# A change to a kernel

A Trainium2 kernel in raw Bass. Each change is traced through the code before it is run; then its result is given, and at the end why.

## The inputs

From the reference program:

~~~python
kernel_name = 'mk_xattn_seq_d1_seqx_r4_1aaac0'
~~~

The reference program's inputs, by name, type and shape:

~~~text
x: float32 [2, 512, 1024]
ctx_4096: float32 [2, 1024, 1024]
mask_BxS2_bf1: bool [2, 1024]
L0_xattn_Wq: float32 [1024, 1024]
L0_xattn_Wout: float32 [1024, 1024]
L0_xattn_ln_gamma: float32 [1024]
L0_xattn_ln_beta: float32 [1024]
~~~

## The kernel

This version passes the check below.

~~~python
import numpy as np
import concourse.bass as bass
from concourse import mybir
F32 = mybir.dt.float32
F32R = mybir.dt.float32r
BF16 = mybir.dt.bfloat16
U8 = mybir.dt.uint8
ALU = mybir.AluOpType
ACT = mybir.ActivationFunctionType
BATCH, S, HID = 2, 512, 1024
T = 1024
HD = 32
P = 128
HPG = P // HD
GROUPS = HID // P
STEPS = GROUPS * BATCH
TOK = BATCH * S
TOK_TILES = TOK // P
KCH = HID // P
TT = T // P
ST = S // P
RING = 4
BIAS = 3 * HD
ROWS = BIAS + 2
SCALE = float(HD) ** -0.5
EPS = 1e-5
BIG = 3.0e38
POOL_TILES = (0, 1, 2, 4, 5, 6)
ADDS = len(POOL_TILES) - 1
SUM_SLOT = 1
DVE_T = 32
M_ITEMS = HPG * ST
EARLY = ST
def keys(a):
    return [("keys", a, 0)]
def maxima(a, *items):
    return [("max", a, i) for i in items]
def bias(a):
    return [("bias", a, 0)]
FIRST_STEP = [
    (keys(1), []),
    ([], []),
    ([], []),
    (maxima(1, 0), maxima(1, 1, 2)),
    (maxima(1, 3), maxima(1, 4, 5)),
    (maxima(1, 6), keys(2) + maxima(1, 7)),
    (maxima(1, 8, 9), maxima(1, 10, 11)),
    (maxima(1, 12, 13), maxima(1, 14, 15) + maxima(2, 0) + bias(1) + maxima(2, 1, 2, 3)),
]
STEP = [
    ([], keys(2)),
    (maxima(1, 4), maxima(1, 5, 6)),
    ([], maxima(1, 7, 8)),
    ([], maxima(1, 9, 10)),
    (maxima(1, 11), maxima(1, 12, 13)),
    ([], maxima(1, 14, 15)),
    (maxima(2, 0), bias(1) + maxima(2, 1)),
    ([], maxima(2, 2, 3)),
]
SUMS_AT = (2, 3)
def is_first(n):
    return isinstance(n, int) and n == 0
def items_of(n):
    return [tuple([i for i in part if n + i[1] < STEPS] for part in slot) for slot in (FIRST_STEP if n == 0 else STEP)]
def flat(items):
    return [i for slot in items for part in slot for i in part]
def vector_items(items):
    return sum(i[0] != "bias" for i in flat(items))
WITH_GROUP = [[("wq", 1)], [("wq", 2)]]
for _g, (_i, _k) in enumerate([(0, 4), (4, 3), (7, 3), (10, 3), (13, 3)]):
    WITH_GROUP.append([("wq", _g + 3)] + [("max", _i + k) for k in range(_k)])
WITH_GROUP.append([("bias", 0)])
ORDER = [("wq", 0), ("keys", 0)] + [i for items in WITH_GROUP for i in items]
BUFFER = {item: at % 2 for at, item in enumerate(ORDER)}
FIRST_PARITY = len(ORDER) % 2
BEFORE = 1 + M_ITEMS
BEFORE_1 = BEFORE + vector_items(FIRST_STEP)
PER_STEP = vector_items(STEP)
STEP_PARITY = (FIRST_PARITY + len(flat(FIRST_STEP))) % 2
def vector_freed(n):
    return BEFORE_1 + PER_STEP * (n - 1)
def build(nc, x, ctx, mask, wq, wout, gamma, beta, out):
    def sb(name, shape, dt):
        return nc.alloc_sbuf_tensor(name, shape, dt)
    ident = sb("ident", [P, P], F32)
    ones = sb("ones", [P, HD], F32)
    QA = sb("QA", [P, STEPS, S], F32)
    R = sb("R", [P, RING * HPG * (T + S)], F32R)
    KSZ, QSZ = HPG * T, HPG * S
    q_at = {2: RING * KSZ, 3: RING * KSZ + QSZ, 1: RING * KSZ + 2 * QSZ, 0: RING * KSZ + 3 * QSZ}
    KS = [R[:, r * KSZ:(r + 1) * KSZ].rearrange("p (h t) -> p h t", h=HPG) for r in range(RING)]
    QS = [R[:, q_at[r]:q_at[r] + QSZ].rearrange("p (h s) -> p h s", h=HPG) for r in range(RING)]
    XTh = R[:, KSZ:KSZ + KCH * TOK].rearrange("p (k s) -> p k s", k=KCH)
    XTl = R[:, KSZ + KCH * TOK:KSZ + 2 * KCH * TOK].rearrange("p (k s) -> p k s", k=KCH)
    KTh = sb("KTh", [P, T], F32R)
    KTl = sb("KTl", [P, T], F32R)
    WTh = [R[:, q_at[1]:q_at[1] + HID], KTh[:, :]]
    WTl = [R[:, q_at[1] + HID:q_at[1] + 2 * HID], KTl[:, :]]
    WOh = R[:, 0:KCH * HID].rearrange("p (k s) -> p k s", k=KCH)
    WOl = R[:, KCH * HID:2 * KCH * HID].rearrange("p (k s) -> p k s", k=KCH)
    a0 = 2 * KCH * HID
    AH = [R[:, a0 + q * HID:a0 + (q + 1) * HID].rearrange("p (g n) -> p g n", g=GROUPS) for q in range(2)]
    AL = [R[:, a0 + (2 + q) * HID:a0 + (3 + q) * HID].rearrange("p (g n) -> p g n", g=GROUPS) for q in range(2)]
    C = [sb(f"C{r}", [P, TT, P], F32) for r in range(RING)]
    YT = [C[3][:, 4 * i:4 * i + 4, :].rearrange("p a c -> p (a c)") for i in range(2)]
    PR = sb("PR", [P, RING, HPG, S], F32)
    XS = PR[:, :, :, :].rearrange("p a b c -> p (a b c)").rearrange("p (t c) -> p t c", t=TOK_TILES)
    acc = sb("acc", [P, HPG, S], F32)
    WS = [acc[:, 2 * g:2 * g + 2, :].rearrange("p a b -> p (a b)") for g in range(2)]
    QTh = sb("QTh", [P, S], F32R)
    QTl = sb("QTl", [P, S], F32R)
    rsum = sb("rsum", [P, S], F32)
    rcol = sb("rcol", [P, S // DVE_T], F32)
    BT = sb("BT", [2 * HPG, S], F32R)
    maskadd = sb("maskadd", [P, BATCH, T], BF16)
    maskrow = rsum[:, :].bitcast(U8).rearrange("p (b t) -> p b t", b=BATCH)
    mx = sb("mx", [P, 2, M_ITEMS], F32)
    mxh = sb("mxh", [P, 2, M_ITEMS], F32R)
    MM = sb("MM", [P, (ST - 1) * 2 * HPG + P], F32)
    onesrow = QA[0:2, STEPS // 2:STEPS // 2 + 8, :]
    aux = sb("aux", [P, P], F32)
    auxm = sb("auxm", [P, P], U8)
    cols = sb("cols", [P, P], F32)
    stats = sb("stats", [P, TOK_TILES, 2, 6], F32)
    mv = sb("mv", [P, TOK_TILES, 2], F32)
    veps = sb("veps", [P, TOK_TILES], F32)
    sd = sb("sd", [P, TOK_TILES], F32)
    rstd = sb("rstd", [P, TOK_TILES], F32)
    newt = sb("newt", [P, TOK_TILES], F32)
    nmr = sb("nmr", [P, TOK_TILES], F32)
    GAM, BET, MSK = 0, 32, 64
    MX = [nc.alloc_psum_tensor(f"MX{i}", [P, T], F32) for i in range(2)]
    SX = [nc.alloc_psum_tensor(f"SX{i}", [P, S], F32) for i in range(2)]
    PV = nc.alloc_psum_tensor("PV", [P, S], F32)
    SM = nc.alloc_psum_tensor("SM", [P, S], F32)
    QP = [PV, SM]
    sem = nc.alloc_semaphore
    const_done = sem("const_done")
    aux_in, aux_ready, aux_t, cols_ready = sem("aux_in"), sem("aux_ready"), sem("aux_t"), sem("cols_ready")
    maskrow_in, mask_ready = sem("maskrow_in"), sem("mask_ready")
    onesrow_ready, onesrow_in = sem("onesrow_ready"), sem("onesrow_in")
    x_in = [sem(f"x_in{t}") for t in range(TOK_TILES)]
    chain = sem("chain")
    var_ready, sd_ready, norm_ready, xn_ready = sem("var_ready"), sem("sd_ready"), sem("norm_ready"), sem("xn_ready")
    xt_ready, y_ready, xt_split = sem("xt_ready"), sem("y_ready"), sem("xt_split")
    w_in = [sem(f"w_in{g}") for g in range(2)]
    wt_ready, wt_hi, wt_lo, q_done, q_copied = sem("wt_ready"), sem("wt_hi"), sem("wt_lo"), sem("q_done"), sem("q_copied")
    c_in = [sem(f"c_in{r}") for r in range(RING)]
    kt_ready, kt_hi, kt_lo, qt_hi, qt_lo = sem("kt_ready"), sem("kt_hi"), sem("kt_lo"), sem("qt_hi"), sem("qt_lo")
    stack_in = [sem(f"stack_in{h}") for h in range(HPG)]
    m_ready, mx_freed, mm_ready, bt_ready, bt_done = (
        sem("m_ready"), sem("mx_freed"), sem("mm_ready"), sem("bt_ready"), sem("bt_done"))
    bias_in = [sem(f"bias_in{h}") for h in range(HPG)]
    sums_turned, recip_ready = sem("sums_turned"), sem("recip_ready")
    scores_ready, exp_done, tile_used, pool_used = sem("scores_ready"), sem("exp_done"), sem("tile_used"), sem("pool_used")
    gate = sem("gate")
    pv_done, pv_copied, sums_done, rsum_done, attn_done = (
        sem("pv_done"), sem("pv_copied"), sem("sums_done"), sem("rsum_done"), sem("attn_done"))
    wo_in = [sem(f"wo_in{g}") for g in range(2)]
    wo_ready, wo_hi, wo_lo = sem("wo_ready"), sem("wo_hi"), sem("wo_lo")
    xr_in = [sem(f"xr_in{q}") for q in range(2)]
    ah_done, al_done, o_ready, o_added = sem("ah_done"), sem("al_done"), sem("o_ready"), sem("o_added")
    out_in = [sem(f"out_in{q}") for q in range(2)]
    ctx_v = ctx.rearrange("b (t p) (g c) -> p b t g c", p=P, c=P)
    xt_v = x.rearrange("b (t p) c -> p (b t) c", p=P)
    out_v = out.rearrange("b (t p) c -> p (b t) c", p=P)
    wq_v = wq.rearrange("(g p) c -> p g c", p=P)
    wo_v = wout.rearrange("(g p) c -> p g c", p=P)
    QAt = QA[:, :, :].rearrange("p (g b) s -> p g (b s)", b=BATCH)
    LOOPS = STEPS // RING - 1
    APART = range(LOOPS * RING + 1, STEPS)
    with nc.Block() as block:
        @block.sync
        def _(sp):
            def load_values(r, b, g):
                sp.dma_start(C[r][:, :, :], ctx_v[:, b, :, bass.ds(g, 1), :].rearrange("p t a c -> p t (a c)")).then_inc(c_in[r], 16)
            def load_wq(par, g):
                sp.dma_start(WS[par], wq_v[:, bass.ds(g, 1), :].rearrange("p a c -> p (a c)")).then_inc(w_in[par], 16)
            for t in range(ST):
                sp.dma_start(XS[:, t, :], xt_v[:, t, :]).then_inc(x_in[t], 16)
            load_values(0, 0, 0)
            load_wq(0, 0)
            for t in range(ST, TOK_TILES):
                sp.dma_start(XS[:, t, :], xt_v[:, t, :]).then_inc(x_in[t], 16)
            load_wq(1, 1)
            load_values(1, 1, 0)
            load_values(2, 0, 1)
            def key_stack(n, u):
                r = u % RING
                sp.wait_ge(kt_hi, n + 1)
                sp.wait_ge(kt_lo, n + 1)
                for h in range(HPG):
                    own = slice(h * HD, (h + 1) * HD)
                    sp.dma_start(KS[r][0:HD, h, :].bitcast(F32), KTh[own, :].bitcast(F32)).then_inc(stack_in[h], 16)
                    sp.dma_start(KS[r][HD:2 * HD, h, :].bitcast(F32), KTl[own, :].bitcast(F32)).then_inc(stack_in[h], 16)
                    sp.dma_start(KS[r][2 * HD:3 * HD, h, :].bitcast(F32), KTh[own, :].bitcast(F32)).then_inc(stack_in[h], 16)
            def query_stack(n, u):
                r = u % RING
                sp.wait_ge(qt_hi, n + 1)
                sp.wait_ge(qt_lo, n + 1)
                for h in range(HPG):
                    own = slice(h * HD, (h + 1) * HD)
                    sp.dma_start(QS[r][0:HD, h, :].bitcast(F32), QTh[own, :].bitcast(F32)).then_inc(stack_in[h], 16)
                    sp.dma_start(QS[r][HD:2 * HD, h, :].bitcast(F32), QTh[own, :].bitcast(F32)).then_inc(stack_in[h], 16)
                    sp.dma_start(QS[r][2 * HD:3 * HD, h, :].bitcast(F32), QTl[own, :].bitcast(F32)).then_inc(stack_in[h], 16)
            def bias_rows(n, u):
                r = u % RING
                sp.wait_ge(bt_done, n + 1)
                for h in range(HPG):
                    sp.dma_start(QS[r][BIAS:ROWS, h, :].bitcast(F32), BT[2 * h:2 * h + 2, :].bitcast(F32)).then_inc(bias_in[h], 16)
            def next_wq(par, g):
                sp.wait_ge(wt_ready, g + 1)
                load_wq(par, g + 2)
            key_stack(0, 0)
            sp.wait_ge(onesrow_ready, 1)
            sp.dma_start(KS[0][BIAS:ROWS, :, :].rearrange("p h t -> p (h t)").bitcast(F32),
                         onesrow.rearrange("p n s -> p (n s)")).then_inc(onesrow_in, 16)
            next_wq(0, 0)
            next_wq(1, 1)
            query_stack(0, 0)
            with sp.Fori(1, GROUPS // 2 - 1) as i:
                for g in range(2):
                    next_wq(g, 2 * i + g)
            sp.wait_ge(q_done, BATCH * (GROUPS - 1))
            query_stack(1, 1)
            bias_rows(0, 0)
            sp.wait_ge(q_done, BATCH * GROUPS)
            key_stack(1, 1)
            sp.wait_ge(onesrow_in, 16)
            for r in range(1, RING):
                sp.dma_start(KS[r][BIAS:ROWS, :, :].bitcast(F32), KS[0][BIAS:ROWS, :, :].bitcast(F32)).then_inc(onesrow_in, 16)
            load_values(3, 1, 1)
            key_stack(2, 2)
            query_stack(2, 2)
            bias_rows(1, 1)
            def step(n, u, g, values, stacks, bias):
                if values:
                    sp.wait_ge(pv_done, n)
                    load_values((u + 3) % RING, (u + 3) % BATCH, g)
                if stacks:
                    key_stack(n + 2, u + 2)
                    query_stack(n + 2, u + 2)
                if bias:
                    bias_rows(n + 1, u + 1)
            with sp.Fori(0, LOOPS) as j:
                for u in range(1, RING + 1):
                    step(RING * j + u, u, 2 * j + (u + 3) // BATCH, True, True, True)
            for n in APART:
                step(n, n % RING, (n + 3) // BATCH, n + 3 < STEPS, n + 2 < STEPS, n + 1 < STEPS)
            sp.wait_ge(sums_done, STEPS)
            for g in range(2):
                sp.dma_start(WS[g], wo_v[:, g, :]).then_inc(wo_in[g], 16)
            for q in range(2):
                sp.dma_start(XS[:, q, :], xt_v[:, q, :]).then_inc(xr_in[q], 16)
            with sp.Fori(0, GROUPS // 2 - 1) as i:
                for g in range(2):
                    sp.wait_ge(wo_ready, 2 * i + g + 1)
                    sp.dma_start(WS[g], wo_v[:, bass.ds(2 * i + g + 2, 1), :].rearrange("p a c -> p (a c)")).then_inc(wo_in[g], 16)
            def store(t, q):
                sp.wait_ge(o_added, 2 * t + 2)
                sp.dma_start(out_v[:, bass.ds(t, 1), :].rearrange("p a c -> p (a c)"), XS[:, 2 + q, :]).then_inc(out_in[q], 16)
            with sp.Fori(0, TOK_TILES // 2 - 1) as i:
                for q in range(2):
                    t = 2 * i + q
                    store(t, q)
                    sp.dma_start(XS[:, q, :], xt_v[:, bass.ds(t + 2, 1), :].rearrange("p a c -> p (a c)")).then_inc(xr_in[q], 16)
            for q in range(2):
                store(TOK_TILES - 2 + q, q)
            for q in range(2):
                sp.wait_ge(out_in[q], 16 * TOK_TILES // 2)
        @block.gpsimd
        def _(pool):
            pool.sem_inc(attn_done, 1)
            nc.gpsimd.memset(aux[:, :], 0.0).then_inc(const_done, 1)
            nc.gpsimd.memset(ident[:, :], 0.0).then_inc(const_done, 1)
            nc.gpsimd.memset(ones[:, :], 1.0).then_inc(const_done, 1)
            pool.wait_ge(const_done, 3)
            nc.gpsimd.affine_select(out=ident[:, :], in_=ident[:, :], compare_op=ALU.not_equal, fill=1.0,
                                    base=0, pattern=[[-1, P]], channel_multiplier=1).then_inc(const_done, 1)
            pool.dma_start(maskrow, mask.rearrange("b t -> (b t)").partition_broadcast(P).rearrange("p (b t) -> p b t", b=BATCH)).then_inc(maskrow_in, 16)
            nc.gpsimd.memset(MM[:, :], 0.0).then_inc(const_done, 1)
            nc.gpsimd.memset(onesrow, 1.0).then_inc(onesrow_ready, 1)
            pool.sem_inc(pool_used, ADDS)
            def normalise(n):
                pool.wait_ge(pv_copied, n + 1)
                pool.wait_ge(rsum_done, n + 1)
                pool.sem_inc(gate, 1)
                at = QA[:, bass.ds(n, 1), :].rearrange("p a s -> p (a s)")
                nc.gpsimd.tensor_tensor(at, at, rsum[:, :], ALU.mult).then_inc(attn_done, 1)
            def add_probs(n, k):
                first, tt = POOL_TILES[0], POOL_TILES[k + 1]
                if is_first(n) and k == 0:
                    pass
                elif k == 0:
                    pool.wait_ge(sums_done, n)
                else:
                    pool.wait_ge(pool_used, ADDS * n + ADDS + k)
                pool.wait_ge(exp_done, 2 + TT * HPG * n + HPG * (tt + 1))
                a = PR[:, first % RING, :, :] if k == 0 else acc[:, :, :]
                nc.gpsimd.tensor_tensor(acc[:, :, :], a, PR[:, tt % RING, :, :], ALU.add).then_inc(pool_used, 1)
            def step(n):
                for k in range(ADDS):
                    add_probs(n, k)
                if not is_first(n):
                    normalise(n - 1)
            step(0)
            with pool.Fori(0, LOOPS) as j:
                for u in range(1, RING + 1):
                    step(RING * j + u)
            for n in APART:
                step(n)
            normalise(STEPS - 1)
        @block.scalar
        def _(act):
            act.wait_ge(const_done, 1)
            act.dma_start(aux[GAM:GAM + KCH, :], gamma.rearrange("(k p) -> k p", p=P)).then_inc(aux_in, 16)
            act.dma_start(aux[BET:BET + KCH, :], beta.rearrange("(k p) -> k p", p=P)).then_inc(aux_in, 16)
            act.dma_start(auxm[MSK:MSK + BATCH * TT, :], mask.rearrange("b (t p) -> (b t) p", p=P)).then_inc(aux_in, 16)
            def deviations(b):
                act.wait_ge(var_ready, b + 1)
                ts = slice(b * ST, (b + 1) * ST)
                nc.scalar.activation(sd[:, ts], veps[:, ts], ACT.Sqrt).then_inc(sd_ready, 1)
            def normalised(b):
                act.wait_ge(norm_ready, b + 1)
                for t in range(b * ST, (b + 1) * ST):
                    nc.scalar.activation(XS[:, t, :], XS[:, t, :], ACT.Identity, scale=rstd[:, t:t + 1],
                                         bias=nmr[:, t:t + 1]).then_inc(xn_ready, 1)
            def scaled(i):
                k = i % KCH
                act.wait_ge(xt_ready, i + 1)
                if i >= 2:
                    act.wait_ge(xt_split, i - 1)
                nc.scalar.activation(YT[i % 2], SX[i % 2][:, :], ACT.Identity, scale=cols[:, GAM + k:GAM + k + 1],
                                     bias=cols[:, BET + k:BET + k + 1]).then_inc(y_ready, 1)
            def key_high(n, par):
                act.wait_ge(kt_ready, n + 1)
                if not is_first(n):
                    for h in range(HPG):
                        act.wait_ge(stack_in[h], 96 * n)
                nc.scalar.activation(KTh[:, :], MX[par][:, :], ACT.Copy).then_inc(kt_hi, 1)
            deviations(0)
            normalised(0)
            key_high(0, BUFFER["keys", 0])
            act.wait_ge(cols_ready, 1)
            for i in range(KCH // 2):
                scaled(i)
            deviations(1)
            for i in range(KCH // 2, KCH):
                scaled(i)
            normalised(1)
            for i in range(KCH, 2 * KCH):
                scaled(i)
            def wt_high(g):
                act.wait_ge(wt_ready, g + 1)
                nc.scalar.activation(WTh[g % 2], MX[BUFFER["wq", g]][:, :], ACT.Copy).then_inc(wt_hi, 1)
            def q_copy(g):
                for b in range(BATCH):
                    act.wait_ge(q_done, BATCH * g + b + 1)
                    nc.scalar.activation(QA[:, bass.ds(BATCH * g + b, 1), :].rearrange("p a s -> p (a s)"),
                                         QP[b][:, :], ACT.Copy).then_inc(q_copied, 1)
            act.sem_inc(q_copied, 2)
            act.wait_ge(onesrow_in, 16)
            wt_high(0)
            for h in range(HPG):
                act.wait_ge(stack_in[h], 3 * 16)
            for g in range(GROUPS):
                if g + 1 < GROUPS:
                    if g >= 1:
                        act.wait_ge(q_done, BATCH * g)
                    wt_high(g + 1)
                q_copy(g)
            def bias_copy(n, par):
                act.wait_ge(bt_ready, n + 1)
                if not is_first(n):
                    for h in range(HPG):
                        act.wait_ge(bias_in[h], 16 * n)
                nc.scalar.activation(BT[:, :], MX[par][0:2 * HPG, 0:S], ACT.Copy).then_inc(bt_done, 1)
            def exps(n, u, tt, pair):
                for h in (2 * pair, 2 * pair + 1):
                    q = TT * HPG * n + HPG * tt + h
                    if h == 0:
                        act.wait_ge(tile_used, TT * n + tt + 1)
                        old, m = (tt - RING, n) if tt >= RING else (tt + RING, n - 1)
                        if old in POOL_TILES:
                            act.wait_ge(pool_used, ADDS * m + ADDS + max(POOL_TILES.index(old), 1))
                    act.wait_ge(scores_ready, q + 1)
                    b = u % BATCH
                    nc.scalar.activation(PR[:, tt % RING, h, :], SX[h % 2][:, :], ACT.Exp, scale=SCALE,
                                         bias=cols[:, MSK + b * TT + tt:MSK + b * TT + tt + 1]).then_inc(exp_done, 1)
            act.sem_inc(exp_done, 2)
            bias_copy(0, BUFFER["bias", 0])
            def pv_copy(n):
                act.wait_ge(pv_done, n + 1)
                nc.scalar.activation(QA[:, bass.ds(n, 1), :].rearrange("p a s -> p (a s)"), PV[:, :], ACT.Copy).then_inc(pv_copied, 1)
            def high_and_bias(n, items, at):
                for kind, a, i in items:
                    if kind == "keys":
                        key_high(n + a, at % 2)
                    if kind == "bias":
                        bias_copy(n + a, at % 2)
                    at += 1
                return at
            def step(n, u, items, at, first=False):
                for tt in range(TT):
                    exps(n, u, tt, 0)
                    if tt == 0 and not first:
                        pv_copy(n - 1)
                    at = high_and_bias(n, items[tt][0], at)
                    exps(n, u, tt, 1)
                    at = high_and_bias(n, items[tt][1], at)
            step(0, 0, FIRST_STEP, FIRST_PARITY, first=True)
            with act.Fori(0, LOOPS) as j:
                for u in range(1, RING + 1):
                    step(RING * j + u, u, STEP, STEP_PARITY)
            for n in APART:
                step(n, n % RING, items_of(n), STEP_PARITY)
            pv_copy(STEPS - 1)
            with act.Fori(0, GROUPS // 2) as i:
                for par in range(2):
                    o = 2 * i + par
                    act.wait_ge(wo_ready, o + 1)
                    nc.scalar.activation(WOh[:, :, bass.ds(o * P, P)], MX[par][:, :].rearrange("p (g n) -> p g n", n=P),
                                         ACT.Copy).then_inc(wo_hi, 1)
        @block.vector
        def _(dve):
            links = [0]
            def link(ins):
                links[0] += 1
                ins.then_inc(chain, 1)
                dve.wait_ge(chain, links[0])
            def statistics(b):
                ts = slice(b * ST, (b + 1) * ST)
                for t in range(b * ST, (b + 1) * ST):
                    dve.wait_ge(x_in[t], 16)
                    for half in range(2):
                        ins = nc.vector.bn_stats(stats[:, t, half, :], XS[:, t, half * 512:(half + 1) * 512])
                link(ins)
                for t in range(b * ST, (b + 1) * ST):
                    ins = nc.vector.bn_aggr(mv[:, t, :], stats[:, t, :, :].rearrange("p a b -> p (a b)"))
                link(ins)
                nc.vector.tensor_scalar(veps[:, ts], mv[:, ts, 1], EPS, None, ALU.add).then_inc(var_ready, 1)
            def norm_factors(b):
                ts = slice(b * ST, (b + 1) * ST)
                dve.wait_ge(sd_ready, b + 1)
                link(nc.vector.reciprocal(rstd[:, ts], sd[:, ts]))
                link(nc.vector.tensor_tensor(newt[:, ts], rstd[:, ts], rstd[:, ts], ALU.mult))
                link(nc.vector.tensor_tensor(newt[:, ts], newt[:, ts], veps[:, ts], ALU.mult))
                link(nc.vector.tensor_scalar(newt[:, ts], newt[:, ts], -0.5, 1.5, ALU.mult, ALU.add))
                link(nc.vector.tensor_tensor(rstd[:, ts], rstd[:, ts], newt[:, ts], ALU.mult))
                nc.vector.scalar_tensor_tensor(nmr[:, ts], mv[:, ts, 0], -1.0, rstd[:, ts], ALU.mult, ALU.mult).then_inc(norm_ready, 1)
            def split_x(i):
                b, k = divmod(i, KCH)
                dst = slice(b * S, (b + 1) * S)
                dve.wait_ge(y_ready, i + 1)
                link(nc.vector.tensor_copy(XTh[:, k, dst], YT[i % 2]))
                nc.vector.tensor_tensor(XTl[:, k, dst], YT[i % 2], XTh[:, k, dst].bitcast(F32), ALU.subtract).then_inc(xt_split, 1)
            def key_low(n, par):
                dve.wait_ge(kt_hi, n + 1)
                nc.vector.tensor_tensor(KTl[:, :], MX[par][:, :], KTh[:, :].bitcast(F32), ALU.subtract).then_inc(kt_lo, 1)
                dve.wait_ge(kt_lo, n + 1)
                dve.sem_inc(mx_freed, 1)
            statistics(0)
            norm_factors(0)
            dve.wait_ge(aux_in, 48)
            dve.wait_ge(const_done, 5)
            nc.vector.tensor_scalar(aux[MSK:MSK + BATCH * TT, :], auxm[MSK:MSK + BATCH * TT, :], BIG, -BIG,
                                    ALU.mult, ALU.add).then_inc(aux_ready, 1)
            dve.wait_ge(aux_t, 1)
            nc.vector.tensor_copy(cols[:, :], SM[:, 0:P]).then_inc(cols_ready, 1)
            key_low(0, BUFFER["keys", 0])
            statistics(1)
            for i in range(KCH // 2):
                split_x(i)
            norm_factors(1)
            for i in range(KCH // 2, 2 * KCH):
                split_x(i)
            dve.wait_ge(maskrow_in, 16)
            for b in range(BATCH):
                ins = nc.vector.tensor_scalar(maskadd[:, b, :], maskrow[:, b, :], BIG, -BIG, ALU.mult, ALU.add)
            link(ins)
            def w_low(g):
                dve.wait_ge(wt_hi, g + 1)
                nc.vector.tensor_tensor(WTl[g % 2], MX[BUFFER["wq", g]][:, :], WTh[g % 2].bitcast(F32), ALU.subtract).then_inc(wt_lo, 1)
            def split_queries(n):
                if not is_first(n):
                    for h in range(HPG):
                        dve.wait_ge(stack_in[h], 96 * n)
                q = QA[:, bass.ds(n, 1), :].rearrange("p a s -> p (a s)")
                nc.vector.tensor_copy(QTh[:, :], q).then_inc(qt_hi, 1)
                dve.wait_ge(qt_hi, n + 1)
                nc.vector.tensor_tensor(QTl[:, :], q, QTh[:, :].bitcast(F32), ALU.subtract).then_inc(qt_lo, 1)
            def maximum(n, u, i, par):
                h, st = divmod(i, ST)
                c = st * HPG + h
                dve.wait_ge(m_ready, M_ITEMS * n + i + 1)
                dve.sem_inc(gate, 1)
                nc.vector.tensor_tensor_reduce(out=MX[par][:, :], in0=MX[par][:, :], in1=maskadd[:, u % BATCH, :], scale=1.0,
                                               scalar=-BIG, op0=ALU.add, op1=ALU.max,
                                               accum_out=mx[:, u % 2, c:c + 1]).then_inc(mx_freed, 1)
            def bias_columns(n, u, freed):
                dve.wait_ge(mx_freed, freed)
                if not is_first(n):
                    dve.wait_ge(bt_ready, n)
                nc.vector.tensor_scalar(mxh[:, u % 2, :], mx[:, u % 2, :], -1.0, None, ALU.mult).then_inc(mm_ready, 1)
                dve.wait_ge(mm_ready, 3 * n + 1)
                hi = mxh[:, u % 2, :].bitcast(F32)
                cols_of = MM[:, 0:ST * 2 * HPG].rearrange("p (s h a) -> p s h a", h=HPG, a=2)
                nc.vector.tensor_copy(cols_of[:, :, :, 0], hi.rearrange("p (s h) -> p s h", h=HPG)).then_inc(mm_ready, 1)
                nc.vector.scalar_tensor_tensor(cols_of[:, :, :, 1], mx[:, u % 2, :].rearrange("p (s h) -> p s h", h=HPG), -1.0,
                                               hi.rearrange("p (s h) -> p s h", h=HPG), ALU.mult, ALU.subtract).then_inc(mm_ready, 1)
            def invert_sums(n, part):
                if part == 0:
                    dve.wait_ge(sums_done, n + 1)
                    dve.wait_ge(attn_done, 1 + n)
                    nc.vector.transpose(rsum[:, :], SM[:, :]).then_inc(sums_turned, 1)
                if part == 1:
                    dve.wait_ge(sums_turned, n + 1)
                    nc.vector.reciprocal(rcol[:, :], rsum[:, :].rearrange("p (b i) -> p b i", i=DVE_T)[:, :, 0]).then_inc(recip_ready, 1)
                if part == 2:
                    dve.wait_ge(recip_ready, n + 1)
                    nc.vector.transpose(rsum[:, :].rearrange("p (b i) -> p b i", i=DVE_T),
                                        rcol[:, :].unsqueeze(2).to_broadcast([P, S // DVE_T, DVE_T])).then_inc(rsum_done, 1)
            w_low(0)
            for g in range(GROUPS):
                if g == 1:
                    dve.wait_ge(q_copied, 2 + 1)
                    split_queries(0)
                for item in WITH_GROUP[g]:
                    if item[0] == "wq":
                        w_low(item[1])
                    if item[0] == "max":
                        maximum(0, 0, item[1], BUFFER[item])
                if g == GROUPS - 2:
                    split_queries(1)
            bias_columns(0, 0, BEFORE)
            def step(n, u, items, at, freed, first=False):
                parts = [] if first else [0, 1, 2]
                for tt in range(TT):
                    for kind, a, i in items[tt][0] + items[tt][1]:
                        if kind == "keys":
                            if a == 2:
                                split_queries(n + a)
                            key_low(n + a, at % 2)
                            freed = freed + 1
                        if kind == "max":
                            maximum(n + a, u + a, i, at % 2)
                            freed = freed + 1
                            if i == M_ITEMS - 1:
                                bias_columns(n + a, u + a, freed)
                        at += 1
                        if parts and tt in SUMS_AT:
                            invert_sums(n - 1, parts.pop(0))
                for part in parts:
                    invert_sums(n - 1, part)
            step(0, 0, FIRST_STEP, FIRST_PARITY, BEFORE, first=True)
            with dve.Fori(0, LOOPS) as j:
                for u in range(1, RING + 1):
                    n = RING * j + u
                    step(n, u, STEP, STEP_PARITY, vector_freed(n))
            for n in APART:
                step(n, n % RING, items_of(n), STEP_PARITY, vector_freed(n))
            for part in range(3):
                invert_sums(STEPS - 1, part)
            dve.sem_inc(wo_lo, 2)
            with dve.Fori(0, GROUPS // 2) as i:
                for par in range(2):
                    o = 2 * i + par
                    dve.wait_ge(wo_hi, o + 1)
                    nc.vector.tensor_tensor(WOl[:, :, bass.ds(o * P, P)], MX[par][:, :].rearrange("p (g n) -> p g n", n=P),
                                            WOh[:, :, bass.ds(o * P, P)].bitcast(F32), ALU.subtract).then_inc(wo_lo, 1)
            dve.wait_ge(attn_done, 1 + STEPS)
            def split_attn(t, q):
                src = QAt[:, :, bass.ds(t * P, P)]
                nc.vector.tensor_copy(AH[q][:, :, :], src).then_inc(ah_done, 1)
                dve.wait_ge(ah_done, t + 1)
                nc.vector.tensor_tensor(AL[q][:, :, :], src, AH[q][:, :, :].bitcast(F32), ALU.subtract).then_inc(al_done, 1)
            def add_residual(t, i, q, stored=True):
                dve.wait_ge(xr_in[q], 16 * (i + 1))
                if stored:
                    dve.wait_ge(out_in[q], 16 * i)
                for half in range(2):
                    dve.wait_ge(o_ready, 2 * t + half + 1)
                    cs = slice(half * 512, (half + 1) * 512)
                    nc.vector.tensor_tensor(XS[:, 2 + q, cs], XS[:, q, cs], MX[q][:, cs], ALU.add).then_inc(o_added, 1)
            split_attn(0, 0)
            split_attn(1, 1)
            for q in range(2):
                add_residual(q, 0, q, stored=False)
                split_attn(q + 2, q)
            with dve.Fori(1, TOK_TILES // 2 - 1) as i:
                for q in range(2):
                    add_residual(2 * i + q, i, q)
                    split_attn(2 * i + q + 2, q)
            for q in range(2):
                add_residual(TOK_TILES - 2 + q, TOK_TILES // 2 - 1, q)
        @block.tensor
        def _(pe):
            pe.wait_ge(const_done, 5)
            def wt_transposes(g):
                pe.wait_ge(w_in[g % 2], 16 * (g // 2 + 1))
                for k in range(KCH):
                    ins = nc.tensor.transpose(MX[BUFFER["wq", g]][:, k * P:(k + 1) * P], WS[g % 2][:, k * P:(k + 1) * P], ident[:, :])
                ins.then_inc(wt_ready, 1)
            def keys_item(n, u, par, loads):
                pe.wait_ge(c_in[u % RING], 16 * loads)
                for t in range(TT):
                    ins = nc.tensor.transpose(MX[par][:, t * P:(t + 1) * P], C[u % RING][:, t, :], ident[:, :])
                ins.then_inc(kt_ready, 1)
            pe.wait_ge(aux_ready, 1)
            nc.tensor.transpose(SM[:, 0:P], aux[:, :], ident[:, :]).then_inc(aux_t, 1)
            keys_item(0, 0, BUFFER["keys", 0], 1)
            def transpose_x(b):
                pe.wait_ge(xn_ready, (b + 1) * ST)
                for k in range(KCH):
                    i = b * KCH + k
                    if i >= 2:
                        pe.wait_ge(y_ready, i - 1)
                    for t in range(ST):
                        ins = nc.tensor.transpose(SX[i % 2][:, t * P:(t + 1) * P], XS[:, b * ST + t, k * P:(k + 1) * P], ident[:, :])
                    ins.then_inc(xt_ready, 1)
            def project(g, b):
                pe.wait_ge(q_copied, 2 * g + b + 1)
                toks = slice(b * S, (b + 1) * S)
                ops = [(WTh, XTh), (WTl, XTh), (WTh, XTl)]
                for k in range(KCH):
                    for o, (w, v) in enumerate(ops):
                        ins = nc.tensor.matmul(QP[b][:, :], w[g % 2][:, k * P:(k + 1) * P], v[:, k, toks],
                                               start=(k == 0 and o == 0), stop=(k == KCH - 1 and o == 2))
                ins.then_inc(q_done, 1)
            transpose_x(0)
            wt_transposes(0)
            transpose_x(1)
            def max_item(n, u, i, par):
                h, st = divmod(i, ST)
                if st == 0:
                    pe.wait_ge(stack_in[h], 96 * (n + 1))
                for half in range(2):
                    cs = slice(half * 512, (half + 1) * 512)
                    ins = nc.tensor.matmul(MX[par][:, cs], QS[u % RING][0:BIAS, h, st * P:(st + 1) * P],
                                           KS[u % RING][0:BIAS, h, cs], start=True, stop=True)
                ins.then_inc(m_ready, 1)
            def bias_item(n, par):
                pe.wait_ge(mm_ready, 3 * (n + 1))
                for st in range(ST):
                    ins = nc.tensor.transpose(MX[par][:, st * P:(st + 1) * P], MM[:, st * 2 * HPG:st * 2 * HPG + P], ident[:, :])
                ins.then_inc(bt_ready, 1)
            def scores(n, u, tt, h):
                q = TT * HPG * n + HPG * tt + h
                if tt == 0:
                    pe.wait_ge(bias_in[h], 16 * (n + 1))
                pe.wait_ge(exp_done, q + 1)
                nc.tensor.matmul(SX[h % 2][:, :], KS[u % RING][0:ROWS, h, tt * P:(tt + 1) * P], QS[u % RING][0:ROWS, h, :],
                                 start=True, stop=True).then_inc(scores_ready, 1)
            def sum_probs(tile, start, stop):
                for h in range(HPG):
                    ins = nc.tensor.matmul(SM[h * HD:(h + 1) * HD, :], ones[:, :], tile(h), start=start, stop=stop,
                                           skip_group_check=True)
                return ins
            def values(n, u, tt):
                pe.wait_ge(exp_done, 2 + TT * HPG * n + HPG * (tt + 1))
                if tt == 0 and not is_first(n):
                    pe.wait_ge(pv_copied, n)
                for h in range(HPG):
                    ins = nc.tensor.matmul(PV[h * HD:(h + 1) * HD, :], C[u % RING][:, tt, h * HD:(h + 1) * HD],
                                           PR[:, tt % RING, h, :], start=(tt == 0), stop=(tt == TT - 1), skip_group_check=True)
                if tt == TT - 1:
                    ins.then_inc(pv_done, 1)
                if tt in POOL_TILES:
                    ins.then_inc(tile_used, 1)
            def direct_sum(n, tt):
                if tt not in POOL_TILES:
                    if tt == min(set(range(TT)) - set(POOL_TILES)):
                        if not is_first(n):
                            pe.wait_ge(sums_turned, n)
                        ins = sum_probs(lambda h: PR[:, tt % RING, h, :], True, False)
                    else:
                        ins = sum_probs(lambda h: PR[:, tt % RING, h, :], False, False)
                    ins.then_inc(tile_used, 1)
            def last_sum(n):
                pe.wait_ge(pool_used, ADDS * n + 2 * ADDS)
                sum_probs(lambda h: acc[:, h, :], False, True).then_inc(sums_done, 1)
            def before_step_0(at):
                kind, i = ORDER[at]
                old, o = ORDER[at - 2]
                if old == "wq":
                    pe.wait_ge(wt_lo, o + 1)
                elif old == "keys":
                    pe.wait_ge(mx_freed, 1)
                else:
                    pe.wait_ge(mx_freed, 1 + o + 1)
                if kind == "wq":
                    wt_transposes(i)
                elif kind == "max":
                    max_item(0, 0, i, at % 2)
                else:
                    bias_item(0, at % 2)
            at = 2
            for g in range(GROUPS):
                end = at + len(WITH_GROUP[g])
                pe.wait_ge(wt_lo, g + 1)
                before_step_0(at)
                if g == 0:
                    pe.wait_ge(xt_split, KCH)
                project(g, 0)
                middle = (at + 1 + end + 1) // 2
                for i in range(at + 1, middle):
                    before_step_0(i)
                if g == 0:
                    pe.wait_ge(xt_split, BATCH * KCH)
                project(g, 1)
                for i in range(middle, end):
                    before_step_0(i)
                at = end
            pe.sem_inc(tile_used, RING)
            pe.wait_ge(onesrow_in, 16)
            def step(n, u, items, before, at, loads, freed, first=False):
                kinds = list(before)
                for tt in range(TT):
                    def mx_item(kind, a, i):
                        nonlocal at, freed
                        if kinds[-2] == "bias":
                            pe.wait_ge(bt_done, n + 1 + (len(kinds) >= 4))
                        else:
                            pe.wait_ge(mx_freed, freed - (kinds[-1] != "bias"))
                        if kind == "keys":
                            keys_item(n + a, u + a, at % 2, loads)
                        elif kind == "bias":
                            bias_item(n + a, at % 2)
                        else:
                            max_item(n + a, u + a, i, at % 2)
                        at += 1
                        freed = freed + (kind != "bias")
                        kinds.append(kind)
                    scores(n, u, tt, 0)
                    scores(n, u, tt, 1)
                    with_01, with_23 = items[tt]
                    if tt >= 1:
                        values(n, u, tt - 1)
                    elif not first:
                        values(n - 1, u + RING - 1, TT - 1)
                    for item in with_01:
                        mx_item(*item)
                    scores(n, u, tt, 2)
                    scores(n, u, tt, 3)
                    for item in with_23[:1]:
                        mx_item(*item)
                    if tt >= 1:
                        direct_sum(n, tt - 1)
                    elif not first:
                        direct_sum(n - 1, TT - 1)
                    if tt == SUM_SLOT and not first:
                        last_sum(n - 1)
                    for item in with_23[1:]:
                        mx_item(*item)
            last_kinds = [item[0] for item in ORDER[-2:]]
            step(0, 0, FIRST_STEP, last_kinds, FIRST_PARITY, 1, BEFORE, first=True)
            pe.wait_ge(onesrow_in, 16 * RING)
            last_kinds = [item[0] for item in flat(STEP)[-2:]]
            with pe.Fori(0, LOOPS) as j:
                for u in range(1, RING + 1):
                    n = RING * j + u
                    step(n, u, STEP, last_kinds, STEP_PARITY, j + 1 + (u + 2) // RING, vector_freed(n))
            for n in APART:
                step(n, n % RING, items_of(n), last_kinds, STEP_PARITY, (n + 2) // RING + 1, vector_freed(n))
            values(STEPS - 1, RING - 1, TT - 1)
            direct_sum(STEPS - 1, TT - 1)
            last_sum(STEPS - 1)
            pe.wait_ge(bt_done, STEPS)
            pe.wait_ge(mx_freed, vector_freed(STEPS - 2) + vector_items(items_of(STEPS - 2)))
            with pe.Fori(0, GROUPS // 2) as i:
                for par in range(2):
                    o = 2 * i + par
                    pe.wait_ge(wo_in[par], 16 * (i + 1))
                    pe.wait_ge(wo_lo, o + 1)
                    for k in range(KCH):
                        ins = nc.tensor.transpose(MX[par][:, k * P:(k + 1) * P], WS[par][:, k * P:(k + 1) * P], ident[:, :])
                    ins.then_inc(wo_ready, 1)
            pe.wait_ge(wo_lo, 2 + GROUPS)
            def project_out(t, q):
                pe.wait_ge(al_done, t + 1)
                for half in range(2):
                    cs = slice(half * 512, (half + 1) * 512)
                    ops = [(AH, WOh), (AL, WOh), (AH, WOl)]
                    for g in range(GROUPS):
                        for o, (a, w) in enumerate(ops):
                            ins = nc.tensor.matmul(MX[q][:, cs], a[q][:, g, :], w[:, g, cs],
                                                   start=(g == 0 and o == 0), stop=(g == GROUPS - 1 and o == 2))
                    ins.then_inc(o_ready, 1)
            with pe.Fori(0, TOK_TILES // 2) as i:
                for q in range(2):
                    project_out(2 * i + q, q)
_INS = ["x", "ctx_4096", "mask_BxS2_bf1", "L0_xattn_Wq", "L0_xattn_Wout", "L0_xattn_ln_gamma", "L0_xattn_ln_beta"]
def kernel(**inputs):
    import numpy as _np
    import concourse.bacc as _bacc
    from concourse import mybir as _mybir
    from concourse.bass_utils import run_bass_kernel_spmd as _run
    nc = _bacc.Bacc("TRN2", target_bir_lowering=False, num_devices=1)
    arrays, args = {}, []
    for name in _INS:
        a = _np.ascontiguousarray(inputs[name])
        if a.dtype == _np.bool_:
            a = a.view(_np.uint8)
        arrays[f"in_{name}"] = a
        args.append(nc.dram_tensor(f"in_{name}", a.shape, _mybir.dt.from_np(a.dtype), kind="ExternalInput").ap())
    out = nc.dram_tensor("out_0", (BATCH, S, HID), F32, kind="ExternalOutput").ap()
    build(nc, *args, out)
    r = _run(nc, [arrays], core_ids=[0])
    return r.results[0]["out_0"]
~~~

## The check

Each version is built for the chip and then run in the instruction-level simulator with its race detector on. The run must end, and the outputs must be finite and agree with the reference within bounds. A version can fail by a data race, a semaphore race, a deadlock, NaN or inf, wrong values, a read of memory that it has not written, or a refusal by the build. The simulator fills memory that was never written with NaN and refuses most reads of bytes that still belong to an earlier tile.

## Change 1, to the kernel above

~~~diff
--- before.py
+++ after.py
@@ -48,16 +48,16 @@
     (maxima(1, 12, 13), maxima(1, 14, 15) + maxima(2, 0) + bias(1) + maxima(2, 1, 2, 3)),
 ]
 STEP = [
-    ([], keys(2)),
-    (maxima(1, 4), maxima(1, 5, 6)),
-    ([], maxima(1, 7, 8)),
-    ([], maxima(1, 9, 10)),
-    (maxima(1, 11), maxima(1, 12, 13)),
+    ([], keys(2) + maxima(1, 4)),
+    (maxima(1, 5), maxima(1, 6, 7)),
+    ([], maxima(1, 8, 9)),
+    ([], maxima(1, 10, 11)),
+    (maxima(1, 12), maxima(1, 13)),
     ([], maxima(1, 14, 15)),
-    (maxima(2, 0), bias(1) + maxima(2, 1)),
+    (maxima(2, 0), maxima(2, 1) + bias(1)),
     ([], maxima(2, 2, 3)),
 ]
-SUMS_AT = (2, 3)
+SUMS_AT = (2, 5, 6)
 def is_first(n):
     return isinstance(n, int) and n == 0
 def items_of(n):
@@ -534,8 +534,8 @@
                     split_queries(1)
             bias_columns(0, 0, BEFORE)
             def step(n, u, items, at, freed, first=False):
-                parts = [] if first else [0, 1, 2]
                 for tt in range(TT):
+                    parts = [SUMS_AT.index(tt)] if tt in SUMS_AT and not first else []
                     for kind, a, i in items[tt][0] + items[tt][1]:
                         if kind == "keys":
                             if a == 2:
@@ -548,10 +548,10 @@
                             if i == M_ITEMS - 1:
                                 bias_columns(n + a, u + a, freed)
                         at += 1
-                        if parts and tt in SUMS_AT:
-                            invert_sums(n - 1, parts.pop(0))
-                for part in parts:
-                    invert_sums(n - 1, part)
+                        if parts:
+                            invert_sums(n - 1, parts.pop())
+                    if parts:
+                        invert_sums(n - 1, parts.pop())
             step(0, 0, FIRST_STEP, FIRST_PARITY, BEFORE, first=True)
             with dve.Fori(0, LOOPS) as j:
                 for u in range(1, RING + 1):
~~~

### Trace

**1. The diff, hunk by hunk.**
- `STEP`: `maxima(1, 4)` moves to slot 0 behind `keys(2)`. Items 5 to 13 shift half a slot to a slot earlier. In slot 6 `bias(1)` moves behind `maxima(2, 1)`. This touches MX parity, `mx_freed`, `bt_done`, `m_ready`, `mm_ready`, `stack_in`.
- `SUMS_AT` becomes `(2, 5, 6)`.
- The vector `step` builds `parts` per slot: one part of `invert_sums`, run after the slot's first item, or at the slot's end if there are no items. This touches rsum, rcol, SM, `sums_turned`, `recip_ready`, `rsum_done`.

**2. Counts.** New `STEP`: keys, max 4..15 (12), max2 0, max2 1, bias, max2 2, max2 3, so 18 items, 17 of them vector items. The old list had the same 18. `PER_STEP` stays 17. `FIRST_STEP` is unchanged at 23 items; `len(ORDER)` is 26, so `FIRST_PARITY` = 0 and `STEP_PARITY` = 1. With 18 even, restarting each step at parity 1 stays consistent. Maxima of each n are still 0..15 once: 0..3 come from the step two before, 4..15 from the step before.

**3. Buffer parity of the moved bias.** Bias goes from index 14 to 15 in the step. Do all engines see this? PE does `at += 1` per item, ACT increments `at` for every item in `high_and_bias`, and DVE does `at += 1` per item. All walk the first part, then the second. Bias lands in the buffer of max2 0, and ACT reads that same buffer.

**4. PE reuse waits in a middle step, V = `vector_freed(n)`.**
- keys: `kinds` = [max, max], waits V-1, which covers the prior step's max2 2, two items back.
- max 4: the last kind is keys and freed = V+1, so it waits V and covers max2 3.
- max 5: waits V+1, so `key_low` has released the keys buffer. `key_low` waits for `kt_hi`, so ACT's read is also over.
- max2 1: freed = V+14, waits V+13, covering max 15.
- bias: freed = V+15, waits V+14, which covers max2 0.
- max2 2: `kinds[-1]` is bias, so the wait is the full V+15, through max2 1, the previous user of its buffer.
- max2 3: `kinds[-2] == "bias"`, len ≥ 4, waits `bt_done` n+2, which is `bias_copy(n+1)`.

Each wait names the right predecessor in the new order.

**5. Last steps.** `LOOPS` = 3 and `APART` = 13, 14, 15. Step 14 drops a = 2: max 4..15, then bias, at parity 1. Its first max waits `vector_freed(14) - 1`, covering step 13's max2 2; its bias waits for all but max 15, so max 14 is released. Step 15 has no items. The closing `pe.wait_ge(mx_freed, vector_freed(STEPS - 2) + ...)` asks for BEFORE_1 + 17·13 + 12, the exact DVE total, and `bt_done` 16 covers the last bias.

**6. Does max 4 in slot 0 read a stack too early?** Item 4 of n+1 is h = 1, st = 0 and waits `stack_in[1]` ≥ 96·(n+2). That stack is issued by SP in its step n-1, so the wait can be met. Could stack n+2 meet it instead? Those DMAs follow `kt_hi` n+3, and `key_high(n+2)` first waits for 96·(n+2) on every `stack_in[h]`. The full count has already arrived, which is the condition the Trainium skill's DMA page sets for data having landed.

**7. Deadlock around slots 0 and 1?** PE's max 5 now sits before scores(1,2) and needs `key_low`, hence ACT's `key_high` at the end of slot 0. ACT needs the four tile-0 scores, which PE issues before keys, and `kt_ready`, also issued. DVE's `split_queries(n+2)` needs stack n+1 only. ACT does not need scores(1,2) before `key_high`, so no loop forms.

**8. Deadlock around the bias?** In slot 6 PE issues max2 0, scores 2 and 3, max2 1, bias. DVE's `bias_columns(n+1)` runs after max 15 in slot 5 and needs `bt_ready` n+1 from the previous step. ACT runs exps of tile 6, then `bias_copy`. PE reaches bias without any tile-7 result. The MM overwrite remains behind `bt_ready`, and mx halves differ: max2 writes half u%2, while bias n+1 reads the other.

**9. The sums, part by part.** Step n handles n-1. Slot 2: after max 8, part 0 waits `sums_done` n (PE `last_sum` in slot 1) and `attn_done` n, that is `normalise(n-2)`. Slot 5: after max 14, part 1 waits `sums_turned` n. Slot 6: after max2 0, part 2 waits `recip_ready` n. The list holds one element, so `pop()` takes it and the trailing `if parts:` does not repeat it. Step 14 slot 6 runs it after its bias; step 15 runs all three by the trailing line; `first=True` leaves step 0 without parts, and `range(3)` after the loop covers 15.

**10. Can the later part 2 leave rsum or SM racing?** The VectorE page warns that same-engine read-after-write needs a semaphore; the waits on `sums_turned` and `recip_ready` remain. Pool reads rsum after `rsum_done`; the next part 0 overwrites it only after `attn_done`. rcol is rewritten only behind that chain. PE restarts SM with `direct_sum(n, 3)` in slot 4 after `sums_turned` n, so the transpose has finished reading that bank.

**11. Does the later part 2 block Pool in a cycle?** Pool runs five adds of step n, then `normalise(n-1)`, waiting for `rsum_done` n from DVE slot 6. ACT's exps of tiles 4 to 7 in step n need only adds of step n, which precede it. Before add(n, 0) Pool passes `normalise(n-2)`, whose part 2 ran in slot 6 of step n-1. PE's slot 6 max2 0 needs max 14 released; part 1, between max 14 and max 15, waits only on a finished transpose. Part 0's `attn_done` wait in slot 2 likewise needs adds of step n-1 and an earlier part 2. No edge points forward.

**12. Weighing.** No shape or allocation changed. The riskiest new access is `bias_item` behind max2 1, writing max2 0's MX buffer; `pe.wait_ge(mx_freed, freed - (kinds[-1] != "bias"))` closes it at V+14. The stretched rsum lifetime is closed by `dve.wait_ge(attn_done, 1 + n)`. No fault was found, so the forecast is a pass.

Verdict before the run: it passes the check (chance of passing: 91 in 100).

### Result

The version passed the check.

## Why change 1 passed

A near version deadlocked:

~~~text
DeadlockException: Deadlock detected!
simulate(): machine quiescent with 45 timeline(s) still parked — deadlock:
  core 0 I-2076: parked on SemWait { wait: SyncWait { sync_type: semaphore, id: 156, ant_name: Some("scores_ready"), wait_mode: sem_ge_imm, wait_value: Some(501), wait_reg: None }, receive_overhead_ns: 8 }
  core 0 I-3070: parked on SemWait { wait: SyncWait { sync_type: semaphore, id: 163, ant_name: Some("sums_done"), wait_mode: sem_ge_imm, wait_value: Some(16), wait_reg: None }, receive_overhead_ns: 11 }
[cut]
~~~

From that version to this one:

~~~diff
--- before.py
+++ after.py
@@ -536,4 +536,5 @@
             def step(n, u, items, at, freed, first=False):
                 for tt in range(TT):
+                    parts = [SUMS_AT.index(tt)] if tt in SUMS_AT and not first else []
                     for kind, a, i in items[tt][0] + items[tt][1]:
                         if kind == "keys":
@@ -548,6 +549,8 @@
                                 bias_columns(n + a, u + a, freed)
                         at += 1
-                        if not first and tt in SUMS_AT and (kind, a, i) == flat(items[tt:tt + 1])[0]:
-                            invert_sums(n - 1, SUMS_AT.index(tt))
+                        if parts:
+                            invert_sums(n - 1, parts.pop())
+                    if parts:
+                        invert_sums(n - 1, parts.pop())
             step(0, 0, FIRST_STEP, FIRST_PARITY, BEFORE, first=True)
             with dve.Fori(0, LOOPS) as j:
~~~

The easiest place to break is step 15. `items_of(15)` filters out every item, since both a = 1 and a = 2 give at least 16, so the item loop body never executes there. The code still owes three parts of `invert_sums(14, ...)`. They run only because `parts` is built per slot from `SUMS_AT` and the line after the item loop, `if parts:` with `invert_sums(n - 1, parts.pop())`, does not depend on an item.

Within its vector `step`, the near version called `invert_sums` only inside the item loop, on `(kind, a, i) == flat(items[tt:tt + 1])[0]`. In step 15 that never happened, so `sums_turned` stayed at 14. PE's `direct_sum(15, 3)`, in slot 4, waits for `sums_turned` 15. PE had by then issued scores of tile 4, up to q = 499.

ACT's next `exps` tile is 5, h = 0, q = 480 + 20 = 500, and it waits for `scores_ready` 501, the printed value. `last_sum(15)` is never reached, so `sums_done` 16 is never met. The message does not name the engine of that second wait: DVE's `invert_sums(15, 0)` and SP's `sp.wait_ge(sums_done, STEPS)` both ask for 16. The deciding rule comes from the code: a wait needs its increment to be issued.

On a chip. No chip run of this version is shown, and a pass in the simulator leaves that open.

The trace in hindsight. The forecast was right. Step 9 decided it: "step 15 runs all three by the trailing line", the line the near version lacked.

Three small slips, none affecting the verdict. Step 1 says that items 5 to 13 shift half a slot to a slot earlier; items 6, 8, 10 and 13 keep their slot and half, and only move to the front of it. Step 2 says "4..15 from the step before" and 0..3 from two before, for each n; n = 0 gets its 16 in the prologue and n = 1 gets all 16 from `FIRST_STEP`. Step 6 says the stack n+1 "is issued by SP in its step n-1"; at n = 1, stack 2 is issued before SP's `Fori`.

The pass settles, for the simulator, the reordered bias of steps 4 and 8 and the later parts 1 and 2 of `invert_sums` of steps 10 and 11. Step 12 ranked the bias buffer as the riskiest access; the near run shows the empty step 15 was a real one.

To carry over. When work is hung on the items of a schedule slot, check the tail steps whose item lists are filtered to empty: each increment that another engine waits for must still be issued there.
